# A change to a kernel

A Trainium2 kernel in raw Bass. Each change is traced through the code before it is run; then its result is given, and at the end why.

## The inputs

From the reference program:

~~~python
kernel_name = 'mk_perceiver_d2_seqx_r4_5e82a1'
~~~

The reference program's inputs, by name, type and shape:

~~~text
x: float32 [32, 32, 256]
ctx_1024: float32 [32, 257, 256]
L0_xattn_W: float32 [256, 256]
L0_xattn_b: float32 [256]
L0_attn_w_attn: float32 [256, 768]
L0_attn_b_attn: float32 [768]
L0_attn_w_proj: float32 [256, 256]
L0_attn_b_proj: float32 [256]
L0_ffn_gate_w: float32 [16, 256]
L0_ffn_Wg: float32 [16, 1024, 256]
L0_ffn_Wu: float32 [16, 1024, 256]
L0_ffn_Wd: float32 [16, 256, 1024]
L0_ffn_Sg: float32 [512, 256]
L0_ffn_Su: float32 [512, 256]
L0_ffn_Sd: float32 [256, 512]
L1_xattn_Wq: float32 [256, 512]
L1_xattn_Wk: float32 [256, 512]
L1_xattn_Wv: float32 [256, 512]
L1_xattn_Wo: float32 [512, 256]
L1_xattn_bo: float32 [256]
L1_attn_Wq: float32 [256, 256]
L1_attn_Wk: float32 [256, 256]
L1_attn_Wv: float32 [256, 256]
L1_attn_Wo: float32 [256, 256]
L1_ffn_rW1: float32 [256, 512]
L1_ffn_rb1: float32 [512]
L1_ffn_rW2: float32 [512, 4]
L1_ffn_rb2: float32 [4]
L1_ffn_We1: float32 [4, 256, 1024]
L1_ffn_be1: float32 [4, 1024]
L1_ffn_We2: float32 [4, 1024, 256]
L1_ffn_be2: float32 [4, 256]
~~~

## The kernel

This version passes the check below. Parts that the changes do not touch are left out, as marked.

~~~python
from contextlib import ExitStack
import concourse.bass as bass
import numpy as np
from concourse import mybir
F32 = mybir.dt.float32
F32R = mybir.dt.float32r
U32 = mybir.dt.uint32
ALU = mybir.AluOpType
ACT = mybir.ActivationFunctionType
AX_X = mybir.AxisListType.X
B, L, D = 32, 32, 256
NK = 257
P = 128
T = B * L
G = T // P
# ... lines 16 to 21 left out
E0, I0, C0 = 16, 1024, 128
# ... lines 23 to 32 left out
C_ID, C_CAUSAL, C_HEAD, C_BATCH, C_INV, C_COS, C_SIN, C_TRI, C_END = np.cumsum(
    [0, P, L, HPT, BG, L, L, L, E1 * E1]).tolist()
K_B, K_BQ, K_BK, K_RB1, K_BE1, K_END = np.cumsum([0, DT, DT, DT, RH // P, E1 * I1 // P]).tolist()
R_B, R_BV, R_BP, R_BO, R_RB2, R_BE2, R_END = np.cumsum([0, D, D, D, D, E1, E1 * D]).tolist()
def sort_steps(n):
    p = 1
    while p < n:
        k = p
        while k >= 1:
            yield p, k
            k //= 2
        p *= 2
def build(nc, a, out, stop=None):
    with ExitStack() as ctx:
        def sb(name, shape, dt=F32):
            return ctx.enter_context(nc.sbuf_tensor(name, shape, dt))
        def sem(name):
            return ctx.enter_context(nc.semaphore(name))
        bank = [ctx.enter_context(nc.psum_tensor(f"bank{i}", [P, 512], F32)) for i in range(8)]
        x = sb("x", [P, G, D])
        z = sb("z", [P, G, D])
        zT = sb("zT", [P, DT, T])
        const = sb("const", [P, C_END])
        bcol = sb("bcol", [P, K_END])
        brow = sb("brow", [BIAS_ROWS, R_END], F32R)
        ones = sb("ones", [BIAS_ROWS, P], F32R)
        w_even = sb("w_even", [P, 3072 + E0 * DT])
        w_odd_at = nc.sbuf_base
        w_odd = sb("w_odd", [P, 4096 + 64])
        stats = sb("stats", [P, G, 6])
        mv = sb("mv", [P, G, 2])
        veps = sb("veps", [P, G])
        std = sb("std", [P, G])
        rstd = sb("rstd", [P, G])
        small = sb("small", [P, 1024])
        arena_at = nc.sbuf_base
        arena = sb("arena", [P, 35904])
        z_dram = nc.dram_tensor("z_rows", [T, D], F32)
        acc_dram = nc.dram_tensor("acc_rows", [T, D], F32)
        def shaped(v, dims):
            if len(dims) == 1:
                return v
            names = "abcdef"[:len(dims)]
            return v.rearrange(f"p ({' '.join(names)}) -> p {' '.join(names)}",
                               **{c: d for c, d in zip(names[1:], dims[1:])})
        def area(off, *dims):
            return shaped(arena[:, off:off + int(np.prod(dims))], dims)
        def rounded(name, off, *dims):
            n = int(np.prod(dims))
            t = nc.alloc_sbuf_tensor_at(name, [P, n], F32R, offset=arena_at + 4 * off)
            return shaped(t[:, :], dims)
        def split(name, off, *dims):
            return rounded(name + "_hi", off, *dims), rounded(name + "_lo", off + int(np.prod(dims)), *dims)
        def matmul3(pe, o, lhsT, rhs, at_l, at_r, start, stop):
            for n, (i, j) in enumerate(((0, 0), (0, 1), (1, 0))):
                r = pe.matmul(o, lhsT[i][at_l], rhs[j][at_r], start=(start and n == 0), stop=(stop and n == 2))
            return r
        ident = const[:, C_ID:C_ID + P]
        brow_raw = area(26000, R_END)[0:1, :]
        bias_zero = area(26000 + R_END, R_END)[0:BIAS_ROWS, :]
        bias_one = area(26000 + 2 * R_END, P)[0:BIAS_ROWS, :]
        ln_var, ln_std, ln_z = sem("ln_var"), sem("ln_std"), sem("ln_z")
        ln_turned, ln_zT_act, ln_zT_dve = sem("ln_turned"), sem("ln_zT_act"), sem("ln_zT_dve")
        dve_chain, act_chain = sem("dve_chain"), sem("act_chain")
        loaded_x = [sem(f"loaded_x{half}") for half in range(2)]
        loaded_c, bias_raw, bias_set = sem("loaded_c"), sem("bias_raw"), sem("bias_set")
        w_loaded = [sem("w_even_loaded"), sem("w_odd_loaded")]
        x_done = sem("x_done")
# ... lines 101 to 106 stand in the diff
            chain[name] += 1
            ins.then_inc(s, 1)
            eng.wait_ge(s, chain[name])
        def sp_weights(sp, k):
            if k >= 2:
                sp.wait_ge(x_done, k - 1)
            v = a[f"w{k}"]
            sp.dma_start((w_even, w_odd)[k % 2][:, 0:v.shape[1]], v).then_inc(w_loaded[k % 2], 16)
        def wait_weights(pe, k):
            pe.wait_ge(w_loaded[k % 2], 16 * (k // 2 + 1))
        def dve_stats(dve, g):
            return dve.bn_stats(stats[:, g, :], x[:, g, :])
        def dve_variances(dve, half):
            gs = slice(4 * half, 4 * half + 4)
            for g in range(4 * half, 4 * half + 4):
                i = dve.bn_aggr(mv[:, g, :], stats[:, g, :])
            link(dve, i)
            dve.tensor_scalar(veps[:, gs], mv[:, gs, 1], EPS, None, ALU.add).then_inc(ln_var, 1)
        def dve_scale(dve, k, half):
            gs = slice(4 * half, 4 * half + 4)
            dve.wait_ge(ln_std, 2 * k + half + 1)
            link(dve, dve.reciprocal(rstd[:, gs], std[:, gs]))
            for g in range(4 * half, 4 * half + 4):
                dve.tensor_scalar(z[:, g, :], x[:, g, :], mv[:, g, 0:1], rstd[:, g:g + 1],
                                  ALU.subtract, ALU.mult).then_inc(ln_z, 1)
        def zT_out(k, j):
            return zT[:, :, 256 * j:256 * j + 256], bank[LN_BANK[k] + j][:, :].rearrange("p (k t) -> p k t", k=DT)
        def dve_zT(dve, k, half):
            dve.wait_ge(ln_turned, 4 * k + 2 * half + 2)
            dve.tensor_copy(*zT_out(k, 2 * half + 1)).then_inc(ln_zT_dve, 1)
        def dve_layernorm_end(dve, k):
            dve_variances(dve, 1)
            dve_zT(dve, k, 0)
            dve_scale(dve, k, 1)
            dve_zT(dve, k, 1)
        def dve_layernorm_loaded(dve, k, count):
            for half in range(2):
                dve.wait_ge(loaded_x[half], count)
                for g in range(4 * half, 4 * half + 4):
                    i = dve_stats(dve, g)
                link(dve, i)
                if half == 0:
                    dve_variances(dve, 0)
                    dve_scale(dve, k, 0)
            dve_layernorm_end(dve, k)
        def dve_added(dve, k, g, added):
            if g >= 1:
                dve.wait_ge(added, g)
                dve_stats(dve, g - 1)
            if g == 4:
                link(dve, dve.memset(tick[:, :], 0.0))
                dve_variances(dve, 0)
            if g == 6:
                dve_scale(dve, k + 1, 0)
            if g == 7:
                dve.wait_ge(added, G)
                link(dve, dve_stats(dve, 7))
                dve.memset(tick[:, :], 0.0).then_inc(x_done, 1)
                dve_layernorm_end(dve, k + 1)
        def act_std(act, k, half):
            act.wait_ge(ln_var, 2 * k + half + 1)
            gs = slice(4 * half, 4 * half + 4)
            act.activation(std[:, gs], veps[:, gs], ACT.Sqrt).then_inc(ln_std, 1)
        def act_zT(act, k, half):
            act.wait_ge(ln_turned, 4 * k + 2 * half + 1)
            act.activation(*zT_out(k, 2 * half), ACT.Copy).then_inc(ln_zT_act, 1)
        def act_layernorm(act, k):
            for half in range(2):
                act_std(act, k, half)
                act_zT(act, k, half)
        def pe_turn_z(pe, k, half):
            for j in (2 * half, 2 * half + 1):
                pe.wait_ge(ln_z, G * k + 2 * j + 2)
                for g in (2 * j, 2 * j + 1):
                    for dt in range(DT):
                        c = dt * 256 + (g % 2) * P
                        i = pe.transpose(bank[LN_BANK[k] + j][:, c:c + P], z[:, g, dt * P:dt * P + P], ident)
                i.then_inc(ln_turned, 1)
# ... lines 185 to 190 stand in the diff
                    if step is not None and 0 <= t - lag < n:
                        step(t - lag)
        ctxT_v = a["ctxT"]
        ctx_v = a["ctx"]
        last_v = a["ctx_last"]
        SLOTS = {0: 4, 3: 2}
        ringT = [area(2056 * s, DT, BG, NK) for s in (0, 1)] + [area(16384 + 2056 * s, DT, BG, NK) for s in (0, 1)]
        ringN = [area(4112 + 2048 * s, BG, 2, D) for s in (0, 1)] + [area(20496 + 2048 * s, BG, 2, D) for s in (0, 1)]
        ringL = [area(8208 + 1024 * s, 1024) for s in (0, 1)] + [area(24592 + 256 * s, 256) for s in (0, 1)]
        RING_END = 10256
        keys_loaded, rows_loaded = ([sem(f"{n}_loaded{s}") for s in range(4)] for n in ("keys", "rows"))
        KEYS_A, ROWS_A = 16 * G // SLOTS[0], 32 * G // SLOTS[0]
        wa_o = w_even[:, 0:DT * D].rearrange("p (k n) -> p k n", k=DT)
        wa_T = w_even[:, DT * D:2 * DT * D].rearrange("p (k n) -> p k n", k=DT)
        zwT = area(RING_END, DT, T)
        a_p = [area(RING_END + 2048 + 272 * s, NK) for s in range(2)]
        a_pT = [area(RING_END + 2592 + 384 * s, 384) for s in range(2)]
        a_att = [area(RING_END + 3360 + 256 * s, D) for s in range(2)]
        a_attT = [area(RING_END + 3872 + 256 * s, D) for s in range(2)]
        zb = small[:, 0:G]
        a_max, a_top, a_nb = small[:, 8:16], small[:, 16:24], small[:, 24:32]
        a_sum, a_inv = small[:, 32:40], small[:, 40:48]
        a_edge = [small[:, 48 + 4 * s:52 + 4 * s] for s in range(2)]
        a_zw, a_zw_out, a_zb, a_zb_out = sem("a_zw"), sem("a_zw_out"), sem("a_zb"), sem("a_zb_out")
        a_s, a_nbias, a_exp, a_edged, a_turn, a_turned = (
            sem("a_s"), sem("a_nbias"), sem("a_exp"), sem("a_edged"), sem("a_turn"), sem("a_turned"))
        a_av, a_norm, a_attturn, a_attturned, a_y, a_x = (
            sem("a_av"), sem("a_norm"), sem("a_attturn"), sem("a_attturned"), sem("a_y"), sem("a_x"))
        def sp_context(sp, k, keys_used, rows_used):
            n = SLOTS[k]
            for g in range(G):
                s = g % n
                if g >= n:
                    sp.wait_ge(keys_used[0], keys_used[1] * (g - n + 1))
                sp.dma_start(ringT[s], ctxT_v[g].rearrange("p (k b n) -> p k b n", k=DT, b=BG)).then_inc(keys_loaded[s], 16)
                if g >= n:
                    sp.wait_ge(rows_used[0], rows_used[1] * (g - n + 1))
                sp.dma_start(ringN[s], ctx_v[g].rearrange("p (b k d) -> p b k d", b=BG, k=2)).then_inc(rows_loaded[s], 16)
                lasts = last_v[g * BG:g * BG + BG, :]
                if k == 0:
                    sp.dma_start(ringL[s][0:BG, 0:D], lasts).then_inc(rows_loaded[s], 16)
                else:
                    for r in EDGE_ROWS:
                        sp.dma_start(ringL[s][r:r + 1, :].rearrange("o (b d) -> o b d", b=BG),
                                     lasts[None]).then_inc(rows_loaded[s], 16)
        def sp_stage_a(sp):
            sp_context(sp, 0, (a_s, 1), (a_av, 1))
        def pe_stage_a(pe):
            wait_weights(pe, 0)
            for n in range(2):
                if n:
                    pe_turn_z(pe, 0, 1)
                pe_wait_zT(pe, 0, n)
                for m in range(DT):
                    for k in range(DT):
                        i = pe.matmul(bank[4 + 2 * n + m][:, :], wa_o[:, k, m * P:m * P + P],
                                      zT[:, k, n * 512:n * 512 + 512], start=(k == 0), stop=(k == DT - 1))
                    i.then_inc(a_zw, 1)
            for g in range(G):
                for k in range(DT):
                    i = pe.matmul(bank[0][:, g:g + 1], zT[:, k, g * P:g * P + P],
                                  bcol[:, K_B + k:K_B + k + 1], start=(k == 0), stop=(k == DT - 1))
            i.then_inc(a_zb, 1)
            pe.wait_ge(a_zw_out, 4)
            pe.wait_ge(a_zb_out, 1)
            def scores(g):
                pe.wait_ge(keys_loaded[g % 4], 16 * (g // 4 + 1))
                if g >= 2:
                    pe.wait_ge(a_exp, g - 1)
# ... lines 260 to 265 left out
            def turn_p(g):
# ... lines 267 to 270 left out
                pe.transpose(bk[:, 0:P], p[:, 0:P], ident)
                pe.transpose(bk[:, P:2 * P], p[:, P:2 * P], ident)
                pe.transpose(bk[0:BG, 2 * P:3 * P], a_edge[g % 2], ident).then_inc(a_turn, 1)
# ... lines 274 to 285 left out
            def turn_att(g):
# ... lines 287 to 289 left out
                pe.transpose(bank[6][:, 0:P], a_att[g % 2][:, 0:P], ident)
                pe.transpose(bank[6][:, P:2 * P], a_att[g % 2][:, P:2 * P], ident).then_inc(a_attturn, 1)
# ... lines 292 to 327 left out
        def dve_stage_a(dve):
# ... lines 329 to 337 left out
            def edges(g):
                dve.wait_ge(a_exp, g + 1)
                dve.reciprocal(a_inv[:, g:g + 1], a_sum[:, g:g + 1])
                dve.tensor_scalar(a_edge[g % 2], const[:, C_BATCH:C_BATCH + BG], a_p[g % 2][:, NK - 1:NK], None,
# ... lines 342 to 360 left out
        S = area(24576, G, H * L)
# ... lines 362 to 372 left out
        SELF_SEMS = ("proj", "k_out", "q_out", "v", "v_out", "vx", "kx_act", "kx_dve", "masked", "s",
                     "lowered", "probs", "turn", "turned", "av", "y", "out", "added")
        self_sems = {k: {s: sem(f"{n}_{s}") for s in SELF_SEMS + more}
                     for k, n, more in ((1, "b", ("kx_pool", "s_out", "sorted", "carried", "flagged")), (4, "e", ("rope", "exp")))}
# ... lines 377 to 384 left out
        def pe_self(pe, k, w):
# ... lines 386 to 399 left out
            def values_in(g):
                if g >= 4:
                    pe.wait_ge(q["v_out"], g - 3)
# ... lines 403 to 409 left out
            def scores(g):
                half = g // 4
                if g % 4 == 0:
# ... lines 413 to 415 left out
                    pe.wait_ge(q["q_out"], 2 * (half + 1))
                    if k == 1:
                        pe.wait_ge(q["kx_act"], 8 * (half + 1))
                        pe.wait_ge(*((q["kx_pool"], 8) if half else (q["kx_dve"], 8)))
                    else:
                        pe.wait_ge(q["kx_act"], 8 * (half + 1))
                        pe.wait_ge(q["kx_dve"], 8 * (half + 1))
                        pe.wait_ge(q["rope"], 8 * (half + 1))
                if g == 0:
                    pe.wait_ge(q["masked"], 2)
                mask, mask_ident = mask_of[k]
                pe.matmul(bank[g % 4][:, :], mask_ident[:, :], mask[:, :], start=True, stop=False, skip_group_check=True)
                for b in range(BG):
                    c = g * P + b * L
                    for kk in range(DT):
                        i = pe.matmul(bank[g % 4][b * L:b * L + L, kk * 256:kk * 256 + 256], qT[:, kk, c:c + L],
                                      Kx[:, half, kk, g % 4 * BG + b, :, :].rearrange("p h j -> p (h j)"),
                                      start=False, stop=(b == BG - 1 and kk == DT - 1), skip_group_check=True)
                i.then_inc(q["s"], 1)
            def turn(g):
                pe.wait_ge(q["probs"], g + 1)
                if g == 0:
                    pe.wait_ge(q["v_out"], G)
                if g >= 2:
                    pe.wait_ge(q["turned"], g - 1)
                for m in range(NQ):
                    i = pe.transpose(bank[4 + g % 2][:, m * P:m * P + P], S[:, g, m * P:m * P + P], ident)
                i.then_inc(q["turn"], 1)
            def values(g):
                pe.wait_ge(q["turned"], g + 1)
                if g % 4 == 0:
                    pe.wait_ge(q["vx"], g // 4 + 2)
                if g >= 1:
                    pe.wait_ge(q["y"], g)
                for b in range(BG):
                    for m in range(NQ):
                        r, kk = (m % 2) * 64, m // 2
                        c = kk * P + b * L
                        i = pe.matmul(bank[6][r:r + 64, c:c + L],
                                      Vx[:, g * BG + b, m, :, :].rearrange("p h d -> p (h d)"),
                                      pT[g % 2][:, m, b * L:b * L + L], start=True, stop=True)
                i.then_inc(q["av"], 1)
            def project(g):
                pe.wait_ge(q["y"], g + 1)
                if k == 4 and g == 0:
                    pe.wait_ge(q["k_out"], 4)
                    pe.wait_ge(q["q_out"], 4)
                elif k == 1 and g < 4 or k == 4 and g >= 4:
                    pe.wait_ge(logits_gone, g % 4 + 5)
                elif k == 1:
                    pe.wait_ge(q["added"], g - 3)
                o = bank[g % 4][:, 0:D]
                for kk in range(DT):
                    i = pe.matmul(o, yT[:, kk, g * P:g * P + P], w(3)[:, kk, :], start=(kk == 0),
                                  stop=(kk == DT - 1 and k == 4))
                if k == 1:
                    i = pe.matmul(o, ones[:, :], brow[:, R_BP:R_BP + D], start=False, stop=True)
                i.then_inc(q["out"], 1)
            def attend(first, end):
                for g in range(first, end + 2):
                    if g < end:
                        turn(g)
                    if first <= g - 1 < end:
                        values(g - 1)
                    if first <= g - 2:
                        project(g - 2)
            pe_wait_zT(pe, k, 0)
            project_in(0)
            pe_turn_z(pe, k, 1)
# ... lines 485 to 502 stand in the diff
                act.activation(Kx[:, n, m, :, h, :], halves(kT, m, n), ACT.Copy,
                               scale=const[:, C_HEAD + h:C_HEAD + h + 1]).then_inc(q["kx_act"], 1)
        def act_turned(act, q, g):
            act.wait_ge(q["turn"], g + 1)
            if g >= 2:
                act.wait_ge(q["av"], g - 1)
            act.activation(pT[g % 2].rearrange("p m t -> p (m t)"), bank[4 + g % 2][:, :],
                           ACT.Copy).then_inc(q["turned"], 1)
        def act_values_out(act, q, g):
            act.wait_ge(q["av"], g + 1)
            act.activation(yT[:, :, g * P:g * P + P], bank[6][:, 0:D].rearrange("p (k t) -> p k t", k=DT),
                           ACT.Copy).then_inc(q["y"], 1)
        def act_attend(act, q, first, end):
            for g in range(first, end + 1):
                if g < end:
                    act_turned(act, q, g)
                if g > first:
                    act_values_out(act, q, g - 1)
        def act_stage_b(act):
            q = self_sems[1]
            def keys(n):
                for m in range(DT):
                    act.wait_ge(q["proj"], 4 * n + m + 1)
                    act.activation(kT[:, m, n * HALF:n * HALF + HALF], bank[m][:, :], ACT.Identity,
                                   bias=bcol[:, K_BK + m:K_BK + m + 1]).then_inc(q["k_out"], 1)
                act.wait_ge(q["k_out"], 2 * n + 2)
            def values_in(g):
                act.wait_ge(q["v"], g + 1)
                act.activation(vrow[:, g, :], bank[4 + g % 4][:, 0:D], ACT.Copy).then_inc(q["v_out"], 1)
            def logits_out(g):
                act.wait_ge(q["s"], g + 1)
                act.activation(S[:, g, :], bank[g % 4][:, :], ACT.Copy).then_inc(q["s_out"], 1)
            keys(0)
            act_spread_keys(act, q, 0, 0)
            for g in range(4):
                values_in(g)
            for g in range(4):
                logits_out(g)
            def prepare(t):
                if t < 4:
                    values_in(4 + t)
                elif t == 4:
                    keys(1)
                elif t == 5:
                    for m in range(DT):
                        act.wait_ge(q["proj"], 7 + m)
                        act.activation(qT[:, m, HALF:T], bank[2 + m][:, :], ACT.Identity, scale=HD ** -0.5,
                                       bias=bq_scaled[:, m:m + 1]).then_inc(q["q_out"], 1)
                else:
                    act_spread_keys(act, q, 0, 1, range(2 * (t - 6), 2 * (t - 5)))
            carried = 0
            def attend(t):
                if t < 4:
                    act_turned(act, q, t)
                if t >= 1:
                    act_values_out(act, q, t - 1)
            for half in range(2):
                src, dst = None, sort_a
                steps = 0
                for s, (p_, k_) in enumerate(sort_steps(L)):
                    if k_ < p_:
                        act.wait_ge(q["sorted"], 30 * half + 2 * s)
                        if carried:
                            act.wait_ge(q["carried"], carried)
                        c = 2 * p_ // k_
                        u = [t.rearrange("p r (c i) -> p r c i", i=k_) if c == L // k_ else
                             t.rearrange("p r (b c i) -> p (r b) c i", c=c, i=k_) for t in (src, dst)]
                        act.activation(u[1][:, :, 0:c:c - 1, :], u[0][:, :, 0:c:c - 1, :],
# ... lines 571 to 585 left out
        def act_stage_e(act):
            q = self_sems[4]
            def keys_queries(n):
                for c in range(4):
                    act.wait_ge(q["proj"], 4 * n + c + 1)
                    dst = (kT, qT)[c // 2]
                    act.activation(dst[:, c % 2, n * HALF:n * HALF + HALF], bank[c][:, :],
                                   ACT.Copy).then_inc(q[("k_out", "q_out")[c // 2]], 1)
            keys_queries(0)
            for g in range(G):
                act.wait_ge(q["v"], g + 1)
                act.activation(vrow[:, g, :], bank[4 + g % 4][:, 0:D], ACT.Copy).then_inc(q["v_out"], 1)
# ... lines 598 to 615 left out
        def pool_self(pool, k):
# ... lines 617 to 619 left out
            pool.tensor_copy(mask[:, :].rearrange("p (h j) -> p h j", j=L),
                             const[:, None, C_CAUSAL:C_CAUSAL + L].broadcast_to([P, H, L])).then_inc(q["masked"], 1)
            pool.tensor_copy(mask_ident[:, :], ident).then_inc(q["masked"], 1)
            pool.memset(arena[:, 16384:24576], 0.0).then_inc(q["vx"], 1)
            pool.wait_ge(q["vx"], 1)
            if k == 1:
# ... lines 626 to 631 left out
                for h in range(HPT):
                    pool.tensor_scalar(Kx[:, 1, 1, :, h, :], halves(kT, 1, 1), const[:, C_HEAD + h:C_HEAD + h + 1],
# ... lines 634 to 637 left out
            for half in range(2):
                gs = slice(4 * half, 4 * half + 4)
                pool.wait_ge(q["v_out"], 4 * half + 4)
# ... lines 641 to 644 left out
        def dve_spread_keys(dve, q, m, n):
            for h in range(HPT):
                dve.tensor_scalar(Kx[:, n, m, :, h, :], halves(kT, m, n), const[:, C_HEAD + h:C_HEAD + h + 1], None,
# ... lines 648 to 653 left out
        def dve_stage_b(dve):
            q = self_sems[1]
            def queries(n):
                for m in range(DT):
                    dve.wait_ge(q["proj"], 4 * n + 3 + m)
                    dve.tensor_scalar(qT[:, m, n * HALF:n * HALF + HALF], bank[2 + m][:, :],
                                      bcol[:, K_BQ + m:K_BQ + m + 1], HD ** -0.5, ALU.add,
                                      ALU.mult).then_inc(q["q_out"], 1)
# ... lines 662 to 666 left out
            for half in range(2):
# ... lines 668 to 670 left out
                for s, (p_, k_) in enumerate(sort_steps(L)):
                    if s:
                        dve.wait_ge(q["sorted"], 30 * half + 2 * s)
# ... lines 674 to 681 left out
                    dve.tensor_tensor(v[:, :, :, 0, :], lo, hi, ALU.max).then_inc(q["sorted"], 1)
                    dve.tensor_tensor(v[:, :, :, 1, :], lo, hi, ALU.min).then_inc(q["sorted"], 1)
                    src, dst = dst, (sort_b if dst is sort_a else sort_a)
                dve.wait_ge(q["sorted"], 30 * half + 30)
# ... lines 686 to 689 left out
                inv = const[:, None, C_INV:C_INV + L].broadcast_to([P, HR, L])
# ... lines 691 to 699 left out
        def dve_stage_e(dve):
            q = self_sems[4]
            swap = [i ^ 1 for i in range(32)]
            cos, sin = (const[:, None, c:c + L].broadcast_to([P, B // 2, L]) for c in (C_COS, C_SIN))
# ... lines 704 to 732 left out
            rope(qT, "q_out", 0)
# ... lines 734 to 741 left out
            rope(qT, "q_out", 1)
# ... lines 743 to 759 left out
        c_up = [area(30624 + 512 * s, 512) for s in range(2)]
        c_sc = area(23552, T // 2)[0:32 + E0, :]
        c_val = area(24064, C0)[0:32 + E0, :]
        c_idx = area(24192, C0)[0:32 + E0, :].bitcast(U32)
        c_idxf = area(24320, C0)[0:32 + E0, :]
        c_val2, c_idx2 = area(24448, C0)[0:E0, :], area(24576, C0)[0:E0, :]
        c_first = area(24704, C0)[0:E0, :]
        c_p = area(24832, G, E0)
        c_valT = area(24960, E0)
        c_idxT = area(24976, E0).bitcast(U32)
        c_xg = area(24992, E0, D)
        c_xgT = [area(29088 + 256 * s, DT, C0) for s in range(2)]
        c_hg = area(29600, 2, 512)
        c_h = area(30624, 2, 512)
        c_hT = [area(31648 + 1024 * s, I0 // P, C0) for s in range(2)]
        c_eo = [area(33696 + 256 * s, D) for s in range(2)]
        c_m, c_r = small[:, 0:G], small[:, 8:16]
        we_loaded = [sem(f"we_loaded{s}") for s in range(3)]
        z_stored, acc_stored = sem("z_stored"), sem("acc_stored")
        c_logit, c_sub, c_exp, c_prob, c_scT, c_sc_out = (
            sem("c_logit"), sem("c_sub"), sem("c_exp"), sem("c_prob"), sem("c_scT"), sem("c_sc_out"))
        c_sgu, c_sgel, c_sh, c_sy, c_sx = sem("c_sgu"), sem("c_sgel"), sem("c_sh"), sem("c_sy"), sem("c_sx")
        c_top, c_topT, c_pick = sem("c_top"), sem("c_topT"), sem("c_pick")
        GOT_FIRST = (0, 1, 4, 8, E0)
        c_got = [sem(f"c_got{s}") for s in range(4)]
        S_BANK = (6, 7, 0, 1, 2, 3, 5, 6)
        def got_by(e):
            return max(s for s in range(4) if GOT_FIRST[s] <= e)
        c_xt, c_xt_out, c_gu, c_gel, c_hm = sem("c_xt"), sem("c_xt_out"), sem("c_gu"), sem("c_gel"), sem("c_hm")
        c_ht, c_hT_act, c_hT_dve, c_down, c_eo_out, c_added = (
            sem("c_ht"), sem("c_hT_act"), sem("c_hT_dve"), sem("c_down"), sem("c_eo_out"), sem("c_added"))
        N_TOP = 3 * (C0 // 8) + 2
        def sp_stage_c(sp):
            sp_weights(sp, 2)
            sp.wait_ge(ln_z, 3 * G)
            sp.dma_start(z_dram.rearrange("(g p) d -> p g d", p=P), z[:, :, :]).then_inc(z_stored, 16)
            for e in range(E0):
                s = e % 3
                if e == 0:
                    sp.wait_ge(x_done, 2)
                if e == 2:
                    sp_weights(sp, 3)
                if e == 3:
                    sp.wait_ge(c_sx, G)
                    sp.dma_start(acc_dram.rearrange("(g p) d -> p g d", p=P), x[:, :, :]).then_inc(acc_stored, 16)
                if e >= 3:
                    sp.wait_ge(c_down, e - 2)
                for j, name in enumerate(("we_g", "we_u", "we_d")):
                    sp.dma_start(we[s][j].rearrange("p k n -> p (k n)"), a[name][e]).then_inc(we_loaded[s], 16)
            sp.wait_ge(c_added, 16 * E0)
            for half in range(2):
                gs = slice(4 * half, 4 * half + 4)
                sp.dma_start(x[:, gs, :], acc_dram.rearrange("(g p) d -> p g d", p=P)[:, gs, :]).then_inc(loaded_x[half], 16)
        def pe_stage_c(pe):
            wait_weights(pe, 2)
            pe_turn_z(pe, 2, 1)
            pe_wait_zT(pe, 2, 0)
            pe_wait_zT(pe, 2, 1)
            for g in range(G):
                for k in range(DT):
                    i = pe.matmul(bank[4][:, g * E0:g * E0 + E0], zT[:, k, g * P:g * P + P], c_gate[:, k, :],
                                  start=(k == 0), stop=(k == DT - 1))
            i.then_inc(c_logit, 1)
            def shared(c):
                m, n = c // 2, c % 2
                if c >= 2:
                    pe.wait_ge(c_sgel, c - 1)
                for w, o in ((c_sg, bank[c % 2]), (c_su, bank[2 + c % 2])):
                    for k in range(DT):
# ... lines 829 to 841 stand in the diff
                    pe.wait_ge(c_sc_out, 2)
                if g == 7:
                    pe.wait_ge(c_top, N_TOP)
                    pe.transpose(bank[4][:, 128:128 + E0], c_val[0:E0, :], ident[0:E0, 0:E0])
                    pe.transpose(bank[4][:, 144:144 + E0], c_idxf[0:E0, :], ident[0:E0, 0:E0]).then_inc(c_topT, 1)
                    pe.wait_ge(c_sx, 1)
                for m in range(IS // P):
                    i = pe.matmul(bank[S_BANK[g]][:, 0:D], c_sT[:, m, g * P:g * P + P], c_sd[:, m, :],
                                  start=(m == 0), stop=(m == IS // P - 1))
                i.then_inc(c_sy, 1)
            def turn_x(e):
                if e == GOT_FIRST[got_by(e)]:
                    pe.wait_ge(c_got[got_by(e)], 16 * (GOT_FIRST[got_by(e) + 1] - e))
                if e >= 1:
                    pe.wait_ge(c_xt_out, e)
                for k in range(DT):
                    i = pe.transpose(bank[0][:, k * P:k * P + P], c_xg[:, e, k * P:k * P + P], ident)
                i.then_inc(c_xt, 1)
            def gate_up(e, c):
                if c == 0:
                    pe.wait_ge(c_xt_out, e + 1)
                    pe.wait_ge(we_loaded[e % 3], 48 * (e // 3 + 1))
                if e >= 1:
                    pe.wait_ge(c_hm, 2 * e - 1 + c)
                elif c == 0:
                    pe.wait_ge(c_pick, 2)
                for j in range(2):
                    for k in range(DT):
                        i = pe.matmul(bank[1 + 2 * j + c][:, :], c_xgT[e % 2][:, k, :],
                                      we[e % 3][j][:, k, c * 512:c * 512 + 512], start=(k == 0), stop=(k == DT - 1))
                i.then_inc(c_gu, 1)
            def turn_h(e, c):
                pe.wait_ge(c_hm, 2 * e + c + 1)
                if e >= 1:
                    pe.wait_ge((c_hT_act, c_hT_dve)[c], e)
                for m in range(4):
                    i = pe.transpose(bank[5 + c][:, m * P:m * P + P], c_h[:, c, m * P:m * P + P], ident)
                i.then_inc(c_ht, 1)
            def down(e):
                pe.wait_ge(c_hT_act, e + 1)
                pe.wait_ge(c_hT_dve, e + 1)
                if e >= 1:
                    pe.wait_ge(c_eo_out, e)
                for m in range(I0 // P):
                    i = pe.matmul(bank[7][:, 0:D], c_hT[e % 2][:, m, :], we[e % 3][2][:, m, :],
                                  start=(m == 0), stop=(m == I0 // P - 1))
                i.then_inc(c_down, 1)
            pe.wait_ge(c_sx, G)
            turn_x(0)
            for e in range(E0 + 1):
                if e < E0:
                    gate_up(e, 0)
                if e >= 1:
                    turn_h(e - 1, 1)
                if e < E0:
                    gate_up(e, 1)
                if e + 1 < E0:
                    turn_x(e + 1)
                if e >= 1:
                    down(e - 1)
                if e < E0:
                    turn_h(e, 0)
        def act_stage_c(act):
            act.wait_ge(c_sub, 1)
            act.activation(c_p, c_p, ACT.Exp).then_inc(c_exp, 1)
            for c in range(8):
                act.wait_ge(c_sgu, c + 1)
                if c >= 2:
                    act.wait_ge(c_sh, c - 1)
# ... lines 911 to 929 left out
        def dve_stage_c(dve):
# ... lines 931 to 939 left out
            dve.tensor_tensor(c_p, logits, m_b, ALU.subtract).then_inc(c_sub, 1)
            dve.wait_ge(c_exp, 1)
            link(dve, dve.tensor_reduce(c_r, c_p, AX_X, ALU.add))
            link(dve, dve.reciprocal(c_r, c_r))
            dve.tensor_tensor(c_p, c_p, r_b, ALU.mult).then_inc(c_prob, 1)
            dve.wait_ge(c_scT, 1)
# ... lines 946 to 981 left out
            def weigh(e):
                dve.wait_ge(c_down, e + 1)
                if e >= 2:
                    dve.wait_ge(c_added, 16 * (e - 1))
# ... lines 986 to 998 left out
        def pool_stage_c(pool):
# ... lines 1000 to 1013 left out
            for e in range(E0):
                pool.wait_ge(c_eo_out, e + 1)
                if e >= 1:
                    pool.wait_ge(c_added, 16 * e)
                pool.indirect_dma_start(acc_dram[:, :], bass.IndirectOffsetOnAxis(ap=c_idxT[:, e:e + 1], axis=0),
                                        c_eo[e % 2], None, compute_op=ALU.add).then_inc(c_added, 16)
# ... lines 1020 to 1032 left out
        (d_qd, d_q_out, d_qkd, d_qk_act, d_qk_dve, d_s, d_nbias, d_exp, d_norm, d_turn, d_turned, d_av, d_a_out,
         d_o, d_o_out, d_y, d_x, d_clear, d_nhi, d_nlo, d_phi) = (sem("d_" + n) for n in (
             "q", "q_out", "qk", "qk_act", "qk_dve", "s", "nbias", "exp", "norm", "turn", "turned", "av", "a_out",
# ... lines 1036 to 1042 left out
        def pe_stage_d(pe):
# ... lines 1044 to 1057 left out
            for half in range(2):
# ... lines 1059 to 1082 left out
                def turn(bb):
# ... lines 1084 to 1087 left out
                    for j in range(2):
                        p = d_p[b % 2][j]
                        for k in range(2):
                            pe.transpose(bank[2 + b % 2][:, k * 256 + j * P:k * 256 + j * P + P],
                                         p[:, k * P:k * P + P], ident)
                        i = pe.transpose(bank[6][0:EDGE, j * P:j * P + P], p[:, NK - 1:NK].broadcast_to([P, EDGE]), ident)
# ... lines 1094 to 1383 left out
        def dve_stage_f(dve):
# ... lines 1385 to 1396 left out
            link(dve, dve.reciprocal(f_r, f_r))
            link(dve, dve.tensor_tensor(f_p, f_p, r_b, ALU.mult))
            other = f_p[:, :, None, :].broadcast_to([P, G, E1, E1])
            own = f_p[:, :, :, None].broadcast_to([P, G, E1, E1])
            tri = const[:, None, C_TRI:C_TRI + E1 * E1].broadcast_to([P, G, E1 * E1])
            dve.tensor_tensor(f_gt, other, own, ALU.is_gt)
            link(dve, dve.tensor_tensor(f_eq, other, own, ALU.is_equal))
            eq, gt = (t.rearrange("p g e f -> p g (e f)") for t in (f_eq, f_gt))
            link(dve, dve.tensor_tensor(eq, eq, tri, ALU.mult))
            link(dve, dve.tensor_tensor(gt, gt, eq, ALU.add))
            link(dve, dve.tensor_reduce(f_rank, f_gt, AX_X, ALU.add))
            link(dve, dve.scalar_tensor_tensor(out=f_cw, in0=f_rank, scalar=2.0, in1=f_p, op0=ALU.is_lt,
                                     op1=ALU.mult))
            def parts(i):
                for m in range(I1 // P):
                    c = 8 * i + m
                    dve.wait_ge(f_gel, c + 1)
                    if m == 0 and i >= 2:
                        dve.wait_ge(f_y, 4 * (i - 1))
                    hi, lo = (t[:, m, :] for t in f_hT[i % 2])
                    dve.tensor_copy(hi, f_tmp[c % 2]).then_inc(f_hi, 1)
                    dve.wait_ge(f_hi, c + 1)
                    dve.tensor_tensor(lo, f_tmp[c % 2], hi.bitcast(F32), ALU.subtract).then_inc(f_lo, 1)
            def residual(i):
                e, n = i // 2, i % 2
                for g in range(4):
                    dve.wait_ge(f_y, 4 * i + g + 1)
                    if e:
                        dve.wait_ge(f_x, 4 * (i - 2) + g + 1)
                    xs = x[:, 4 * n + g, :]
                    dve.scalar_tensor_tensor(out=xs, in0=bank[4 + g][:, 0:D], scalar=f_cw[:, 4 * n + g, e:e + 1],
                                             in1=xs, op0=ALU.mult, op1=ALU.add).then_inc(f_x, 1)
            for e in range(E1):
                parts(2 * e)
                parts(2 * e + 1)
                residual(2 * e)
                residual(2 * e + 1)
        block = ctx.enter_context(nc.Block())
        last = 5 if stop is None else stop
        @block.sync
        def _(sp):
            for half in range(2):
                gs = slice(4 * half, 4 * half + 4)
                sp.dma_start(x[:, gs, :], a["x"].rearrange("(g p) d -> p g d", p=P)[:, gs, :]).then_inc(loaded_x[half], 16)
                if half == 0:
                    sp.dma_start(const[:, :], a["const"]).then_inc(loaded_c, 16)
            sp_weights(sp, 0)
            sp.dma_start(bcol[:, :], a["bcol"]).then_inc(loaded_c, 16)
            sp.dma_start(brow_raw, a["brow"]).then_inc(bias_raw, 16)
            sp_stage_a(sp)
            sp_weights(sp, 1)
            if last >= 2:
                sp_stage_c(sp)
            if last >= 3:
                sp_stage_d(sp)
            if last >= 5:
                sp_stage_f(sp)
            if last == 2:
                sp.wait_ge(loaded_x[1], 32)
            sp.wait_ge(x_done, last + 1)
            sp.dma_start(out.rearrange("(g p) d -> p g d", p=P), x[:, :, :]).then_inc(stored, 16)
            sp.wait_ge(stored, 16)
        stages = range(last + 1)
        @block.tensor
        def _(pe):
            for k in stages:
                if k == 0:
                    pe.wait_ge(loaded_c, 32)
# ... lines 1465 to 1472 stand in the diff
        def _(act):
            act_layernorm(act, 0)
            act.wait_ge(bias_set, 1)
            act.wait_ge(bias_raw, 16)
            act.activation(brow[0:1, :], brow_raw, ACT.Copy).then_inc(bias_set, 1)
            for k in stages:
                (act_stage_a, act_stage_b, act_stage_c, act_stage_d, act_stage_e, act_stage_f)[k](act)
                if k in (0, 1, 2, 4):
                    act_layernorm(act, k + 1)
        @block.vector
        def _(dve):
            dve.memset(bias_one, 1.0)
            link(dve, dve.memset(bias_zero, 0.0))
            dve.tensor_copy(ones[:, :], bias_one)
            dve.tensor_copy(brow[:, :], bias_zero).then_inc(bias_set, 1)
            dve_layernorm_loaded(dve, 0, 16)
            for k in stages:
                (dve_stage_a, dve_stage_b, dve_stage_c, dve_stage_d, dve_stage_e, dve_stage_f)[k](dve)
            if last == 5:
                dve.wait_ge(f_x, 4 * NF)
                dve.memset(tick[:, :], 0.0).then_inc(x_done, 1)
        @block.gpsimd
        def _(pool):
            pool.wait_ge(bias_set, 2)
            pool.tensor_tensor(brow[BIAS_ROWS - 1:BIAS_ROWS, :], brow_raw, brow[0:1, :].bitcast(F32),
                               ALU.subtract).then_inc(bias_set, 1)
            if last >= 1:
                pool_self(pool, 1)
            if last >= 2:
                pool_stage_c(pool)
            if last >= 3:
                pool_stage_d(pool)
            if last >= 4:
                pool_self(pool, 4)
            if last >= 5:
                pool_stage_f(pool)
def constants():
    p = np.arange(P)
    c = np.zeros((P, C_END), np.float32)
    c[:, C_ID:C_ID + P] = np.eye(P)
    c[:, C_CAUSAL:C_CAUSAL + L] = np.where(np.arange(L)[None] <= (p % L)[:, None], 0.0, NEG)
    c[:, C_HEAD:C_HEAD + HPT] = (p // HD)[:, None] == np.arange(HPT)[None]
    c[:, C_BATCH:C_BATCH + BG] = (p // L)[:, None] == np.arange(BG)[None]
    c[:, C_INV:C_INV + L] = (1.0 / np.arange(1, L + 1))[None]
    exponent = np.arange(HD // 2, dtype=np.float32) * np.float32(2.0 / HD)
    inv_freq = np.float32(10000.0) ** (-exponent)
    angles = inv_freq[(p % HD) // 2][:, None] * np.arange(L, dtype=np.float32)[None]
    c[:, C_COS:C_COS + L] = np.cos(angles)
    c[:, C_SIN:C_SIN + L] = np.sin(angles) * np.where(p % 2 == 0, -1.0, 1.0)[:, None]
    e = np.arange(E1)
    c[:, C_TRI:C_TRI + E1 * E1] = (e[None, :] < e[:, None]).reshape(1, -1)
    return c
def tiled(w):
    k, n = w.shape
    return w.reshape(k // P, P, n).transpose(1, 0, 2).reshape(P, -1)
def lay_out(i):
    v = {}
    v["x"] = i["x"].reshape(T, D)
    v["const"] = constants()
    col = lambda w: w.reshape(-1, P).T
    ba = i["L0_attn_b_attn"]
    v["bcol"] = np.concatenate([col(i["L0_xattn_b"]), col(ba[0:D]), col(ba[D:2 * D]), col(i["L1_ffn_rb1"]),
                                col(i["L1_ffn_be1"])], 1)
    v["brow"] = np.concatenate([i["L0_xattn_b"], ba[2 * D:], i["L0_attn_b_proj"], i["L1_xattn_bo"],
                                i["L1_ffn_rb2"], i["L1_ffn_be2"].reshape(-1)])[None]
    c = i["ctx_1024"].reshape(G, BG, NK, D)
    v["ctxT"] = c.reshape(G, BG, NK, DT, P).transpose(0, 4, 3, 1, 2).reshape(G, P, -1)
    v["ctx"] = c[:, :, 0:2 * P].reshape(G, BG, 2, P, D).transpose(0, 3, 1, 2, 4).reshape(G, P, -1)
    v["ctx_last"] = c[:, :, 2 * P].reshape(B, D)
# ... lines 1542 to 1569 left out
~~~

## The check

Each version is built for the chip and then run in the instruction-level simulator with its race detector on. The run must end, and the outputs must be finite and agree with the reference within bounds. A version can fail by a data race, a semaphore race, a deadlock, NaN or inf, wrong values, a read of memory that it has not written, or a refusal by the build. The simulator fills memory that was never written with NaN and refuses most reads of bytes that still belong to an earlier tile.

## Change 1, to the kernel above

~~~diff
--- before.py
+++ after.py
@@ -101,6 +101,7 @@
         stored = sem("stored")
         tick = sb("tick", [P, 1])
         chain = {"dve": 0, "act": 0}
+        WARM = (12, 26, 8, 12, 14, 10, 2)
         LN_BANK = (0, 4, 4, 0, 4, 4)
         def link(eng, ins):
             name, s = ("dve", dve_chain) if eng is nc.vector else ("act", act_chain)
@@ -185,6 +186,9 @@
         def pe_wait_zT(pe, k, half):
             pe.wait_ge(ln_zT_act, 2 * k + half + 1)
             pe.wait_ge(ln_zT_dve, 2 * k + half + 1)
+        def pe_keep_warm(pe, n, bank_no):
+            for _ in range(n):
+                pe.matmul(bank[bank_no][:, 0:256], ident, const[:, 0:256], start=True, stop=True)
         def staggered(n, *steps):
             for t in range(n + len(steps) - 1):
                 for lag, step in reversed(list(enumerate(steps))):
@@ -485,18 +489,27 @@
             pe_wait_zT(pe, k, 1)
             for g in range(G if k == 4 else 4):
                 values_in(g)
+            if k == 4:
+                pe_keep_warm(pe, WARM[0], 6)
             for g in range(4):
                 scores(g)
             for g in range(G if k == 4 else 4, G):
                 values_in(g)
             project_in(1)
             if k == 1:
+                pe.wait_ge(q["v_out"], G)
+                pe.wait_ge(q["sorted"], WARM[1])
+                pe_keep_warm(pe, WARM[2], 7)
                 for g in range(4, G):
                     scores(g)
             attend(0, 4)
             if k == 4:
+                pe_keep_warm(pe, WARM[3], 7)
                 for g in range(4, G):
                     scores(g)
+            else:
+                pe.wait_ge(q["sorted"], 60)
+                pe_keep_warm(pe, WARM[4], 7)
             attend(4, G)
         def act_spread_keys(act, q, m, n, heads=range(HPT)):
             for h in heads:
@@ -829,13 +842,12 @@
                         i = pe.matmul(o[:, :], w[:, k, m * P:m * P + P], zT[:, k, n * 512:n * 512 + 512],
                                       start=(k == 0), stop=(k == DT - 1))
                 i.then_inc(c_sgu, 1)
+            pe.wait_ge(c_prob, 1)
+            for g in range(G):
+                i = pe.transpose(bank[5 + g // 4][0:E0, (g % 4) * P:(g % 4) * P + P], c_p[:, g, :], ident)
+            i.then_inc(c_scT, 1)
             for c in range(8):
                 shared(c)
-                if c == 0:
-                    pe.wait_ge(c_prob, 1)
-                    for g in range(G):
-                        i = pe.transpose(bank[5 + g // 4][0:E0, (g % 4) * P:(g % 4) * P + P], c_p[:, g, :], ident)
-                    i.then_inc(c_scT, 1)
             pe.wait_ge(c_sh, 8)
             for g in range(G):
                 if g == 0:
@@ -1465,8 +1477,13 @@
                     pe_turn_z(pe, 0, 0)
                 (pe_stage_a, lambda e: pe_self(e, 1, w_b), pe_stage_c, pe_stage_d,
                  lambda e: pe_self(e, 4, w_e), pe_stage_f)[k](pe)
+                if k == 2:
+                    pe.wait_ge(c_added, 16 * E0)
+                    pe_keep_warm(pe, WARM[5], 1)
                 if k in (0, 1, 2, 4):
                     pe_turn_z(pe, k + 1, 0)
+                    if k in (1, 4):
+                        pe_keep_warm(pe, WARM[6], LN_BANK[k + 1] + 3)
                 if k == last and k < 5:
                     pe_turn_z(pe, k + 1, 1)
         @block.scalar
~~~

### Trace

1. Hunks in order.
- H1: constant `WARM = (12, 26, 8, 12, 14, 10, 2)`.
- H2: helper `pe_keep_warm`, `n` matmuls into `bank[bank_no][:, 0:256]` from `ident` and `const[:, 0:256]`.
- H3: in `pe_self`, 12 matmuls to bank 6 (k=4, after `values_in`). For k=1, waits on `v_out` and `sorted` (26), then 8 matmuls to bank 7. For k=4, 12 to bank 7 after `attend(0, 4)`; for k=1 there, wait `sorted` 60 and 14 to bank 7.
- H4: in stage C, the `c_p` transposes (banks 5, 6) and `c_scT` move ahead of `shared(0)`.
- H5: after stage 2, wait `c_added` 256 and 10 to bank 1; after `pe_turn_z(k+1, 0)` for k in 1, 4, 2 matmuls to bank `LN_BANK[k + 1] + 3` = 7.

2. H1 and H2, operand legality. `const` has C_END columns: 128 + 32 + HPT + 4 + 3·32 = 260 even before HPT and E1², so columns 0:256 exist. `ident` is [128,128] and both operands are F32. The output of 256 fp32 is 1 KiB, half a bank. PE waits `loaded_c` 32 before any stage, so `const` is written. With `start=True` each matmul overwrites its 256 columns and clears the whole bank's bits on four quadrants, so each call needs columns 0:256 free of live data, no open accumulation group in the bank, and no reader on another engine still unordered.

3. H5, k=2: bank 1 is used in stage C by `gate_up` (c=0, j=0). The wait `c_added, 16 * E0` = 256 comes after 16 scatter DMAs, each issued after `c_eo_out`, which follows `c_down`, which PE issued after the `c_hT_*` waits, hence after `turn_h` and its `c_hm` wait. All expert reads of bank 1 are therefore behind it. Pool waits `16 * e` before each DMA, so at 256 all have landed, with no mixing of increments. SP and Pool reach that value without PE's next stage. Then `pe_turn_z(3, 0)` writes banks 0 and 1 on the same PE queue, where matmuls complete in program order. Clean.

4. H5, k=1 and k=4: `pe_turn_z` half 0 writes banks 4 and 5 (j=0, 1). Bank 7 gets j=3 only in the later `pe_turn_z(..., 1)`, after the warm matmuls in PE order. The last bank 7 reader in `pe_self` is ACT's value copy for g=7, covered because `turn(0)` waits `q["v_out"], G`. ACT and DVE read bank 7 for the layer norm only after later `ln_turned` increments. No conflict.

5. H4: is `c_prob` reachable before any `shared`? PE increments `c_logit` first; DVE subtracts and increments `c_sub`; ACT's first act in stage C is `wait_ge(c_sub, 1)` then Exp, and only then does it wait on `c_sgu`. DVE then reaches `c_prob`. No cycle shows. Banks 5 and 6 held layer-norm output of k=2; both `pe_wait_zT(pe, 2, ·)` calls precede and mean ACT and DVE have read them. `shared` writes banks `c % 2` and `2 + c % 2`, disjoint from 5 and 6. The moved code took no wait away from `shared(0)` itself.

6. H3, k=1, first wait. `values_in(4..7)` and `project_in(1)` are issued before `wait_ge(q["v_out"], G)`. ACT copies values 4 to 7 in `prepare(0..3)`, during half 0's sort. `sort_steps(32)` gives 1+2+3+4+5 = 15 steps, two increments each, so 30 per half; 26 is the end of step 13. Up to there DVE depends on ACT's carries, and ACT's `prepare` needs `v` and `proj`, already issued by PE. Scores 4 to 7 feed only half 1. Some DVE lines are left out, and they are taken to need nothing that PE issues later. Bank 7's g=7 values have been copied once `v_out` is 8, so the warm writes meet no reader.

7. H3, k=1, wait for 60. `attend(0, 4)` is issued by then, with `project(0..3)`, and `attend(4, G)` starts with `turn(4)`, which needs `probs` 5. ACT produces that from DVE's `lowered`, which comes after DVE's own `wait_ge(q["sorted"], 30 * half + 30)` = 60. ACT's `attend(t)` work in half 1 needs only turns and values of g 0 to 3, already issued. No deadlock; bank 7 is still idle.

8. H3, k=4, bank 7: `attend(0, 4)` contains `turn(0)`, which waits `v_out` 8. That closes bank 7 there.

9. H3, k=4, bank 6. Here the loop is `range(G)`, eight trips. ACT's reader is `act.activation(vrow[:, g, :], bank[4 + g % 4][:, 0:D], ACT.Copy).then_inc(q["v_out"], 1)` after `wait_ge(q["v"], g + 1)`. Values g=2 and g=6 therefore sit in bank 6, columns 0:256. The matmul lines of `values_in` are left out, but this reader fixes their bank.

10. Trips by hand. g=0..3: no `v_out` wait, banks 4, 5, 6, 7. g=4: `v_out` ≥ 1, bank 4. g=6: `v_out` ≥ 3, bank 6 rewritten. g=7: `v_out` ≥ 4, bank 7. Immediately next is `pe_keep_warm(pe, WARM[0], 6)`, twelve writes to bank 6 columns 0:256. Do they need `v_out` ≥ 7? Yes, since that is when ACT has read g=6. PE has only seen 4.

11. Could another wait cover it? The next PE wait on `v_out` 8 is in `turn(0)`, after the warm matmuls and `scores`. `project_in(0)` and the `pe_wait_zT` calls precede the values, so they cannot report the copy of g=6. The helper itself has no wait. On the machine, after g=7 issues, ACT may still have copies 4, 5 and 6 ahead of it, so PE writes the same bytes ACT reads. The Trainium skill says TensorE writing while ScalarE reads one bank and quadrant is a `PSUM_COLLISION`, with wrong data read. If PE wins outright, `vrow[:, 6, :]` gets columns of `const`.

12. Weighing: the bank 6 warm-up in stage E is the one unordered pair; banks 1 and 7 and the moved transposes are closed by waits. Wrong values could follow, but the missing order is what the race detector meets first. The forecast is a data race on bank 6 between the warm-up matmuls and ACT's copy of values g=6.

Verdict before the run: it fails with a data race (chance of passing: 4 in 100).

### Result

The version failed with a data race.

~~~text
PsumBankConflict: PSUM bank conflict (core 0): Activation READ(bank6) and the earlier PE WRITE(bank6) both use PSUM bank 6, partitions 0-31, and nothing orders them: the earlier instruction is PE instruction #2060 and engine Activation is only synchronized with PE instructions through #2050.
Prior Instruction I-3045 :  PE Matmult out=[dt.float32@bank6_set:[[512, 128], [1, 256]]] in=[dt.float32@const_set:[[284, 128], [1, 256]], dt.float32@const_set:[[284, 128], [1, 128]]] start_tensor_calc=True stop_tensor_calc=True tile_size=(128, 128) tile_position=(0, 0) 
Current Instruction I-5753 : ACT Activation wait:S[e_v]>=7 out=[dt.float32@arena_set+35328:[[35904, 128], [1, 256]]] in=[dt.float32@bank6_set:[[512, 128], [1, 256]], 0, 1, 0] func=ActivationFunctionType.Copy  update:S[e_v_out]++1
~~~

## Trying a fix

Steps 9 to 11 found it: ACT's read of bank 6 at `e_v` >= 7 copies g=6, yet PE #2060, a warm-up write, lies beyond #2050 and has seen only `v_out` 4. The repair tried here supplies `v_out` 7, when that copy is done, before `WARM[0]` starts.

~~~diff
--- before.py
+++ after.py
@@ -491,4 +491,5 @@
                 values_in(g)
             if k == 4:
+                pe.wait_ge(q["v_out"], 7)
                 pe_keep_warm(pe, WARM[0], 6)
             for g in range(4):
~~~

ACT copies the values in order, so `v_out` 7 means that g=2 and g=6 have left bank 6. No cycle arises: `project_in(0)` and all eight `values_in` trips are issued before the wait, and the printed ACT code needs nothing later from PE. The other warm-ups, on banks 1 and 7, already stand behind waits. The remaining risk is a fault hidden in left-out lines, which seems small. Chance of passing: 91 in 100.

The patched version passed the check.

The pass confirms that `v_out` 7 orders ACT's copies out of bank 6 before the warm-up; the patched version was not run on a chip. It cures the fault with no more order than that bank needs. What it gives up is overlap: the twelve matmuls no longer run beside the copies of g=4 to 6. The remaining hunks were not tested alone.

## Why change 1 failed

A new PE write to a quadrant of a PSUM bank must be ordered after the reads that other engines still owe there. In `values_in` the wait `pe.wait_ge(q["v_out"], g - 3)` protects only the entry four trips back. Before the change that was enough, because bank 6 was next written by `values`, behind the wait on `v_out` for G in `turn(0)`.

A chip could be harmed too, as step 11 says. The failing version was not run on a chip.

The trace in hindsight. The forecast was right. Steps 9 to 11 decided it. Step 6's "in `prepare(0..3)`, during half 0's sort" and step 7's `attend(t)` timing rest on left-out call sites. Step 4 names one reader too many: in the layer norm only DVE reads bank 7, through `dve_zT` with j=3, while `act_zT` reads banks 4 and 6; its conclusion for bank 7 still holds. Step 9 took the matmul's bank from the reader, and the message confirms that reader. The patched version keeps every warm-up and the moved transposes, so the checker accepted those in that run; this settles nothing about the chip.

To carry over. When filler matmuls are added to a PSUM bank, find the reads that other engines make of the earlier data in the written quadrants, and check that some wait PE has already passed orders them before the write; a wait guarding a ring's refill trails the newest entries.
